# Transformer layer: rotary causal attention and capacity-limited top-2 mixture of experts

A Trainium2 kernel in raw Bass, and a series of changes to it. Each change is traced through the code, then its result is given.

Each engine runs one long stream through an attention phase and then an expert phase. The attention phase is software-pipelined over `b`, four groups `g` and eight slots `u`: PE computes scores twice (`pass1` for the maxima, `pass2` for the exponentials) and fits small pieces into one shared PSUM area `misc`, while vector, scalar and pool do maxima, exponentials, rotary products, layer norm and routing. Tokens are scattered by pool into `tok`, and the expert phase multiplies them by weights that are split into a high and a low part. Batch 8 runs its slots only up to `LATE_FROM`; the remaining slots of batches 8 and 9 are called from the expert phase through `LATE_SLOTS`. All order between engines comes from counted semaphores such as `p1_done`, `pf_out`, `ld_raw`, `w_half` and `w_ready`.

## The inputs

The reference program's inputs, by name, type and shape:

~~~text
L0_attn_x: float32 [8, 512, 256]
L0_attn_Wq: float32 [256, 256]
L0_attn_bq: float32 [256]
L0_attn_Wk: float32 [256, 256]
L0_attn_bk: float32 [256]
L0_attn_Wv: float32 [256, 256]
L0_attn_bv: float32 [256]
L0_attn_Wo: float32 [256, 256]
L0_attn_bo: float32 [256]
L0_ffn_router_w: float32 [256, 8]
L0_ffn_router_b: float32 [8]
L0_ffn_w_c_fc: float32 [8, 256, 1024]
L0_ffn_b_c_fc: float32 [8, 1, 1024]
L0_ffn_w_gate: float32 [8, 256, 1024]
L0_ffn_b_gate: float32 [8, 1, 1024]
L0_ffn_w_c_proj: float32 [8, 1024, 256]
L0_ffn_b_c_proj: float32 [8, 1, 256]
~~~

## The kernel

This version passes the check below. Parts that the changes do not touch are left out, as marked.

~~~python
import concourse.bass as bass
from concourse import mybir
from contextlib import ExitStack
import numpy as np
F32 = mybir.dt.float32
F32R = mybir.dt.float32r
BF16 = mybir.dt.bfloat16
I32 = mybir.dt.int32
ALU = mybir.AluOpType
ACT = mybir.ActivationFunctionType
AXX = mybir.AxisListType.X
P = 128
BATCH, T, C = 8, 512, 256
TT = T // P
CK = C // P
HEADS, DH = 16, 16
GH = 4
NG = HEADS // GH
NP = 4
ZROW = NP * DH
MROW = ZROW + 1
ROWS = MROW + 1
SLOTS = 8
FILLS = 12
E, K, HID = 8, 2, 1024
CAP = int(1.2 * K * T // E)
EROWS = BATCH * CAP
NSLOT = E * EROWS
HK = HID // P
EPS = 1e-5
MASKED = -1e30
RSQRT_MAGIC = float(0x5F3759DF)
THETA = 10000.0
FIRST_LOAD_AT = ((7, 3, 2), (8, 0, 6))
FIRST_SPLIT_AT = ((8, 0, 1), (8, 0, 3), (8, 1, 3))
LATE_FROM = (2, 2)
COS, SIN = 0, T
IDENT = 2 * T
CAUSAL = IDENT + P
LATER = CAUSAL + P
TRI = LATER + P
RANK = TRI + P
NCONST = RANK + E
def wait(eng, sem, n):
    if isinstance(n, int) and n <= 0:
        return
    eng.wait_ge(sem, n)
def wait_apart(eng, sem, n, passed):
    wait(eng, sem, n)
    if not isinstance(n, int):
        eng.sem_inc(passed, 1)
def there(b, first, last):
    return not isinstance(b, int) or first <= b <= last
class Region:
    def __init__(self, nc, place):
        self.nc, (self.at, self.end) = nc, place
    def skip(self, size):
        self.at += size
    def take(self, name, shape, dt=F32):
        offset = self.at
        self.at += int(np.prod(shape[1:])) * (2 if dt == BF16 else 4)
        assert self.at <= self.end
        return self.nc.alloc_sbuf_tensor_at(name, shape, dt, offset=offset, align_bytes=4)[:]
def set_apart(nc, ctx, name, size):
    place = nc.sbuf_base, nc.sbuf_base + size
    ctx.enter_context(nc.sbuf_tensor(name, [P, size // 4], F32))
    assert nc.sbuf_base == place[1]
    return place
def attention_phase(nc, d, rt, block, outer):
    ctx = ExitStack()
    with ctx:
        def sb(name, shape, dt=F32):
            return ctx.enter_context(nc.sbuf_tensor(name, shape, dt))
        def sem(name):
            rt[name] = outer.enter_context(nc.semaphore(name))
            return rt[name]
# ... lines 77 to 87 left out
        ones_bf = kept.take("ones_bf", [P, P], BF16)
        zeros = early.take("zeros", [P, NSLOT * C // P // FILLS])
        wq = early.take("wq", [P, CK, C])
        wk = early.take("wk", [P, CK, C])
# ... lines 92 to 151 left out
        ld_max = sem("ld_max")
        st_zero, st_tok = sem("st_zero"), sem("st_tok")
        made, z_ready = sem("made"), sem("z_ready")
        ld_ones, wr_set = sem("ld_ones"), sem("wr_set")
# ... lines 156 to 164 left out
        o_out, lg_out, pf_out = sem("o_out"), sem("lg_out"), sem("pf_out")
        mv1_done, mv2_done, xn_done, h_done = sem("mv1_done"), sem("mv2_done"), sem("xn_done"), sem("h_done")
        sin_done, rope_done, oh_done, dlt_done, put_done = (sem("sin_done"), sem("rope_done"), sem("oh_done"),
                                                            sem("dlt_done"), sem("put_done"))
        rs1_done, rs2_done = sem("rs1_done"), sem("rs2_done")
        cos_done, hilo_done, xr_done = sem("cos_done"), sem("hilo_done"), sem("xr_done")
        dve_step, newton1, newton2 = sem("dve_step"), sem("newton1"), sem("newton2")
        hilo_half = sem("hilo_half")
        sp_passed, dve_passed, pool_passed = sem("sp_passed"), sem("dve_passed"), sem("pool_passed")
        PIECES = {
            (0, 0): ("M", 0), (0, 1): ("H", 0), (0, 2): ("H", 1), (0, 3): ("A", 0), (0, 4): ("L", 0), (0, 5): ("R", 0),
            (0, 6): ("X", 0), (0, 7): ("X", 1),
            (1, 0): ("M", 0), (1, 1): ("Q", 0), (1, 3): ("A", 0), (1, 4): ("Q", 1), (1, 5): ("F", 0),
            (1, 6): ("Q", 2),
            (2, 0): ("M", 0), (2, 1): ("Q", 3), (2, 3): ("A", 0), (2, 4): ("V", 0), (2, 5): ("T", 0),
            (2, 6): ("T", 1), (2, 7): ("V", 1),
            (3, 0): ("M", 0), (3, 1): ("O", 0), (3, 2): ("O", 1), (3, 3): ("A", 0),
        }
        Q_AT = ((1, 1), (1, 4), (1, 6), (2, 1))
        FIRST = [at for at in sorted(PIECES) if PIECES[at][0] in "XQV"]
        def bank_of(b, g, u):
            return ps[:, FIRST.index((g, u)), :] if isinstance(b, int) and b == -1 else misc
        def piece_there(b, g, kind):
            s = 4 * b + g
            return {
                "M": there(s, 1, 32) if isinstance(b, int) else True,
                "A": there(s, 3, 34) if isinstance(b, int) else True,
                "X": there(b, -1, 6), "Q": there(b, -1, 6), "V": there(b, -1, 6),
                "T": there(b, 1, 8), "O": there(b, 1, 8),
                "H": there(b, 2, 9), "L": there(b, 2, 9), "R": there(b, 2, 9), "F": there(b, 2, 9),
            }[kind]
# ... lines 196 to 209 left out
        def last_piece(b, g, u):
            if isinstance(b, int) and b == -1:
                return None
            keys = sorted(PIECES)
            at = keys.index((g, u))
            for back in range(1, 2 * len(keys)):
                k = at - back
                bb = b if k >= 0 else b - 1
                gg, uu = keys[k % len(keys)]
                kind, n = PIECES[gg, uu]
                if (not isinstance(bb, int) or bb >= -1) and piece_there(bb, gg, kind):
                    if isinstance(bb, int) and bb == -1 and kind not in "XQV":
                        continue
                    return freed(bb, gg, kind, n)
            return None
        def before_late(b):
            return [(g, u) for g in range(NG) for u in range(SLOTS)
                    if not (isinstance(b, int) and b == BATCH) or (g, u) < LATE_FROM]
        @block.sync
        def _(sp):
            def load_x(b):
                wait(sp, xn_done, b)
                sp.dma_start(x_in[:], d["x"][bass.ts(b, T), :].rearrange("(t p) c -> p t c", p=P)).then_inc(ld_x, 16)
            def store_hilo(b, n):
                wait(sp, hilo_done, 4 * b + n + 1)
                dst = rt["qk"][b, n % 2, :, bass.ts(n // 2, P), :]
                sp.dma_start(dst.rearrange("h p t -> p h t"), hilo[:, n].bitcast(F32)).then_inc(st_hilo[n // 2], 16)
            def load_stack(b, g):
                wait_apart(sp, st_hilo[g // 2], 32 * (b + 1), sp_passed)
                wait_apart(sp, p2_done, 16 * (4 * b + g - 3), sp_passed)
                for side, stack, parts in ((0, qst, (0, 1, 0, 1)), (1, kst, (0, 0, 1, 1))):
                    for c, part in enumerate(parts):
                        src = rt["qk"][b, side, part, bass.ts(g, GH * DH), :]
                        sp.dma_start(stack[c * DH:(c + 1) * DH, g].bitcast(F32), src.rearrange("(h d) t -> d h t", d=DH))\
                            .then_inc(ld_stack[g], 16)
            def send_max(b, g):
                s = 4 * b + g
                wait(sp, negmax_out, s)
                wait(sp, p2_done, 16 * (s - 4))
                sp.dma_start(qst[MROW:MROW + 1, (g - 1) % 4].bitcast(F32), negmax[:, (g - 1) % 2, :].bitcast(F32))\
                    .then_inc(ld_max, 16)
            def body_slot(b, g, u):
                if isinstance(b, int) and (b, g, u) in FIRST_LOAD_AT:
                    rt["load_first_weights"](sp, FIRST_LOAD_AT.index((b, g, u)))
                if u == 0 and g == 0 and there(b, 1, 6):
                    load_x(b + 1)
                if u == 0 and g < 3 and there(b, 1, 7):
                    load_stack(b, g + 1)
                if u == 0 and g == 3 and there(b, 0, 6):
                    load_stack(b + 1, 0)
                if u == 1 and piece_there(b, g, "M"):
                    send_max(b, g)
                if (g, u) == (1, 4) and there(b, 1, 8):
                    wait(sp, o_out, 2 * (b - 1))
                    sp.dma_start(xr[:], d["x"][bass.ts(b - 1, T), :].rearrange("(t p) c -> p t c", p=P))\
                        .then_inc(ld_xr, 16)
                if (g, u) in ((1, 7), (2, 2), (2, 4), (3, 1)) and there(b, 0, 6):
                    store_hilo(b + 1, ((1, 7), (2, 2), (2, 4), (3, 1)).index((g, u)))
                if (g, u) == (3, 4) and there(b, 1, 8):
                    wait(sp, o_out, 2 * b)
                    sp.dma_start(rt["x1"][bass.ts(b - 1, T), :].rearrange("(t p) c -> p t c", p=P), x1[:])\
                        .then_inc(st_x1, 16)
            def body(b):
                for g, u in before_late(b):
                    body_slot(b, g, u)
# ... lines 275 to 293 left out
        def _(pe):
# ... lines 295 to 330 left out
            def turn(dst, src_of, n):
                for k in range(n):
                    last = nc.tensor.transpose(dst[:, bass.ts(k, P)], src_of(k), ident)
                return last
            def piece(b, g, u):
                kind, n = PIECES[g, u]
                if not piece_there(b, g, kind):
                    return
                s, misc = 4 * b + g, bank_of(b, g, u)
# ... lines 340 to 375 left out
                elif kind == "H":
                    wait(pe, h_done, b - 1)
                    turn(misc, lambda k: hn[:, k, bass.ts(n, P)], TT).then_inc(hT_done, 1)
                elif kind == "L":
# ... lines 380 to 402 left out
            def body(b):
                for g in range(4):
                    s = 4 * b + g
                    for u in range(SLOTS):
                        if (g, u) not in before_late(b):
                            continue
                        if there(b, 0, 7):
                            pass1(b, g, u)
                        if not isinstance(b, int) or 0 <= s - 2 <= 31:
                            pass2(s - 2, (g - 2) % 4, u)
                        if u in (3, 5, 7) and (not isinstance(b, int) or 0 <= s - 2 <= 31):
                            pv(s - 2, b - (g < 2), (g - 2) % 4, (u - 3) // 2)
                        if u == 1 and (not isinstance(b, int) or 0 <= s - 3 <= 31):
                            pv(s - 3, b - (g < 3), (g - 3) % 4, 3)
                        if (g, u) in PIECES:
# ... lines 418 to 432 left out
        def _(act):
            A = nc.scalar.activation
# ... lines 435 to 443 left out
            def max_out(b, g):
                s = 4 * b + g
                wait(act, maxT_done, s)
                wait(act, p2_done, 16 * (s - 3) + 1)
                A(negmax[:, (g - 1) % 2, :], misc[0:GH, :], ACT.Copy, scale=-1.0).then_inc(negmax_out, 1)
            def body_slot(b, g, u):
                s = 4 * b + g
                if u == 1 and piece_there(b, g, "M"):
                    max_out(b, g)
                if u == 2 and (not isinstance(b, int) or 0 <= s - 3 <= 31):
                    wait(act, pv_done, 4 * (s - 2))
                    wait(act, atT_done, s - 3)
                    A(pv_sb[:], pvb, ACT.Copy).then_inc(pv_out, 1)
                if (g, u) in ((0, 7), (1, 0)) and piece_there(b, g, "X"):
                    n = g
                    wait(act, xT_done, 2 * b + 2 + n + 1)
                    wait(act, v_done, 2 * (b + 1))
                    A(xnT[:, n, :], bank_of(b, 0, 6 + n), ACT.Copy).then_inc(xT_out, 1)
                if (g, u - 1) in Q_AT and piece_there(b, g, "Q"):
                    n = Q_AT.index((g, u - 1))
                    wait(act, qk_done, 4 * b + 4 + n + 1)
                    wait(act, cos_done, 4 * b + 4 + n - 1)
                    wait(act, sin_done, 4 * b + 4 + n - 1)
                    part = 2 * (n % 2) + n // 2
                    A(qk_b[:, n % 2, :], bank_of(b, g, u - 1), ACT.Identity, bias=bqk[:, part:part + 1])\
                        .then_inc(qk_out, 1)
                if (g, u) in ((2, 6), (2, 7)) and piece_there(b, g, "T"):
                    n = u - 6
                    wait(act, oT_done, 2 * b - 2 + n + 1)
                    wait(act, o_done, 2 * (b - 1))
                    A(attnT[:, n, :], misc, ACT.Copy).then_inc(oT_out, 1)
                if (g, u) in ((0, 2), (0, 3)) and there(b, 2, 9):
                    n = u - 2
                    wait(act, hT_done, 2 * (b - 2) + n + 1)
                    A(hT[:, n, :], misc, ACT.Copy).then_inc(hT_out, 1)
                if (g, u) == (0, 5) and there(b, 2, 9):
                    wait(act, lt_done, b - 1)
                    A(lgT[:], misc[:, 0:P], ACT.Copy).then_inc(lt_out, 1)
                if (g, u) == (1, 4) and there(b, 2, 9):
                    wait(act, dlt_done, b - 1)
                    A(ex[:], dlt[:], ACT.Exp).then_inc(ex_done, 1)
                if not isinstance(b, int) or 0 <= s - 2 <= 31:
                    exps(s - 2, u)
            def body(b):
                for g, u in before_late(b):
                    body_slot(b, g, u)
# ... lines 490 to 509 left out
        def _(dve):
            V = nc.vector
            count = [0]
            def settle(steps_per_body, b, k, ins):
                ins.then_inc(dve_step, 1)
                dve.wait_ge(dve_step, (count[0] + k) if isinstance(b, int) else (count[0] + (b - 2) * steps_per_body + k))
            class Chain:
                def __init__(self, b):
                    self.b, self.k = b, 0
                def __call__(self, ins):
                    self.k += 1
                    settle(DVE_STEPS, self.b, self.k, ins)
            def layer_stats(chain, src, stats, mv, done):
                for k in range(TT):
                    ins = V.bn_stats(stats[:, k, :], src[:, k, :])
                chain(ins)
                if not isinstance(chain.b, int):
                    dve.sem_inc(dve_passed, 1)
                for k in range(TT):
                    ins = V.bn_aggr(mv[:, k, :], stats[:, k, :])
                ins.then_inc(done, 1)
            def normalise(dst, src, mv, rs, done):
                for k in range(TT):
                    ins = V.tensor_scalar(dst[:, k, :], src[:, k, :], mv[:, k, 0:1], rs[:, 1, k:k + 1],
                                          ALU.subtract, ALU.mult)
                ins.then_inc(done, 1)
# ... lines 536 to 556 left out
            def probabilities(chain, b):
                wait(dve, ex_done, b - 1)
                pr = rt["prob"][:, bass.ts(b - 2, TT * K)].rearrange("p (t k) -> p t k", k=K)
                chain(V.tensor_scalar(dlt[:], ex[:], 1.0, None, ALU.add))
                chain(V.reciprocal(dlt[:], dlt[:]))
                chain(V.tensor_copy(pr[:, :, 0], dlt[:]))
                chain(V.tensor_tensor(pr[:, :, 1], ex[:], dlt[:], ALU.mult))
            def slots(chain, b, part):
                if part == 0:
                    wait(dve, pf_done, b - 1)
                    V.tensor_tensor(posm[:], misc[:, 0:TT * K * E].rearrange("p (t k e) -> p t k e", t=TT, k=K),
                                    onehot[:], ALU.mult).then_inc(pf_out, 1)
                    return
                dve.wait_ge(pf_out, b - 1)
                chain(V.reduce_sum(pos[:], posm[:], AXX))
                chain(V.tensor_scalar(over[:], pos[:], float(CAP - 1), float(NSLOT), ALU.is_gt, ALU.mult))
                chain(V.tensor_scalar(pos[:], pos[:], float(CAP - 1), base[:, 0:1], ALU.min, ALU.add))
                chain(V.scalar_tensor_tensor(slot_f[:], picked[:].rearrange("p k t -> p t k"), -float(EROWS),
                                             pos[:], ALU.mult, ALU.add))
                chain(V.tensor_copy(rt["slot"][:, bass.ts(b - 2, TT * K)], slot_f[:].rearrange("p t k -> p (t k)")))
                V.tensor_tensor(put_at[:].rearrange("p (t k) -> p t k", k=K), slot_f[:], over[:], ALU.add)\
                    .then_inc(put_done, 1)
                chain(V.tensor_scalar(base[:], base[:], float(CAP), None, ALU.add))
            def body_slot(chain, b, g, u):
# ... lines 581 to 604 left out
                if (g, u) in ((0, 6), (0, 7), (1, 1)) and there(b, 2, 9):
                    route(chain, b, ((0, 6), (0, 7), (1, 1)).index((g, u)))
                if there(b, 0, 7):
                    wait(dve, p1_done, 8 * s + u + 1)
# ... lines 609 to 612 left out
                                 ps[:, S1 + 2 * (u % 2):S1 + 2 * (u % 2) + 2, 0:P * (i + 1)], AXX)\
                        .then_inc(red_done, 1)
                if (g, u) == (0, 0) and there(b, -1, 6):
                    wait(dve, ld_x, 16 * (b + 2))
                    layer_stats(chain, x_in, stats1, mv1, mv1_done)
                if (g, u) == (0, 5) and there(b, -1, 6):
                    wait(dve, rs1_done, b + 2)
                    wait(dve, xT_done, 2 * (b + 1))
                    normalise(xn, x_in, mv1, rs1, xn_done)
                if (g, u) == (2, 6) and there(b, 2, 9):
                    probabilities(chain, b)
                if (g, u) in ((1, 6), (2, 1)) and there(b, 2, 9):
                    slots(chain, b, g - 1)
                if (g, u) in ((1, 3), (1, 6), (2, 0), (2, 5)) and there(b, -1, 6):
                    n = ((1, 3), (1, 6), (2, 0), (2, 5)).index((g, u))
                    wait_apart(dve, qk_out, 4 * b + 4 + n + 1, dve_passed)
                    wait_apart(dve, hilo_done, 4 * b + 4 + n - 1, dve_passed)
                    chain(V.stream_shuffle(rope_s[:, n % 2, :], qk_b[:, n % 2, :], [i ^ 1 for i in range(32)]))
                    V.tensor_tensor(rope_s[:, n % 2, :], rope_s[:, n % 2, :], sin, ALU.mult).then_inc(sin_done, 1)
                if (g, u) in ((1, 4), (1, 7), (2, 1), (2, 7)) and there(b, -1, 6):
                    n = ((1, 4), (1, 7), (2, 1), (2, 7)).index((g, u))
                    wait(dve, sin_done, 4 * b + 4 + n + 1)
                    wait(dve, cos_done, 4 * b + 4 + n + 1)
# ... lines 636 to 645 left out
                if (g, u) == (3, 7) and piece_there(b, g, "O"):
                    wait(dve, rs2_done, b)
                    wait(dve, st_tok, 16 * 8 * (b - 1))
                    wait(dve, hT_done, 2 * (b - 1))
                    normalise(hn, x1, mv2, rs2, h_done)
            def body(b):
                chain = Chain(b)
                for g, u in before_late(b):
                    body_slot(chain, b, g, u)
                    if isinstance(b, int) and (b, g, u) in FIRST_SPLIT_AT:
                        rt["split_first_hi"](dve, FIRST_SPLIT_AT.index((b, g, u)))
                return chain if not there(b, -1, 7) else chain.k
            DVE_STEPS = 4 + 1 + 1 + 11 + 4 + 6 + 4
            chain = Chain(0)
            V.memset(wr[:], 0.0).then_inc(wr_set, 1)
            body_slot(chain, -1, 0, 0)
            chain(V.memset(v_sb[:], 1.0))
            V.memset(ones_bf[:], 1.0).then_inc(made, 1)
            chain(V.memset(base[:], float(E * EROWS)))
            dve.wait_ge(ld_const, 16)
# ... lines 666 to 684 left out
        def _(pool):
            G = nc.gpsimd
            def rsqrt(before, mv, rs, done, newton_step):
                k = [0]
                def step(ins):
                    k[0] += 1
                    ins.then_inc(newton_step, 1)
                    wait_apart(pool, newton_step, NEWTON * before + k[0], pool_passed)
                v, y, a = rs[:, 0, :], rs[:, 1, :], rs[:, 2, :]
                step(G.tensor_scalar(v, mv[:, :, 1], EPS, None, ALU.add))
                step(G.tensor_scalar(y.bitcast(I32), v.bitcast(I32), -0.5, RSQRT_MAGIC, ALU.mult, ALU.add))
                for it in range(3):
                    step(G.tensor_tensor(a, y, y, ALU.mult))
                    step(G.tensor_tensor(a, a, v, ALU.mult))
                    step(G.tensor_scalar(a, a, -0.5, 1.5, ALU.mult, ALU.add))
                    if it < 2:
                        step(G.tensor_tensor(y, y, a, ALU.mult))
                G.tensor_tensor(y, y, a, ALU.mult).then_inc(done, 1)
            SCATTER_AT = ((2, 1), (2, 3), (2, 4), (2, 6))
            NEWTON = 13
            def body_slot(b, g, u):
                s = 4 * b + g
                if (g, u) == (0, 1) and there(b, -1, 6):
                    wait(pool, mv1_done, b + 2)
                    wait_apart(pool, xn_done, b + 1, pool_passed)
                    rsqrt(b + 1, mv1, rs1, rs1_done, newton1)
                if (g, u) == (3, 4) and there(b, 1, 8):
                    wait(pool, mv2_done, b)
                    wait_apart(pool, h_done, b - 1, pool_passed)
                    rsqrt(b - 1, mv2, rs2, rs2_done, newton2)
                if (g, u - 1) in Q_AT and there(b, -1, 6):
                    n = Q_AT.index((g, u - 1))
                    wait(pool, qk_out, 4 * b + 4 + n + 1)
                    wait(pool, rope_done, 4 * b + 4 + n - 1)
                    G.tensor_tensor(rope_c[:, n % 2, :], qk_b[:, n % 2, :], cos, ALU.mult).then_inc(cos_done, 1)
                if (g, u) in ((1, 5), (2, 0), (2, 2), (2, 7)) and there(b, -1, 6):
                    n = ((1, 5), (2, 0), (2, 2), (2, 7)).index((g, u))
                    wait(pool, rope_done, 4 * b + 4 + n + 1)
                    wait_apart(pool, st_hilo[n // 2], 32 * (b + 1), pool_passed)
                    G.tensor_scalar(hilo[:, n, 0, :], rope_s[:, n % 2, :], 1.0, 0.0, ALU.mult, ALU.add)\
                        .then_inc(hilo_half, 1)
                    pool.wait_ge(hilo_half, 4 * b + 4 + n + 1)
                    G.tensor_tensor(hilo[:, n, 1, :], rope_s[:, n % 2, :], hilo[:, n, 0, :].bitcast(F32),
                                    ALU.subtract).then_inc(hilo_done, 1)
                if (g, u) == (2, 1) and there(b, 1, 8):
                    wait(pool, ld_xr, 16 * b)
                    G.tensor_tensor(xr[:], xr[:], bo_all[:].unsqueeze(1).to_broadcast([P, TT, C]), ALU.add)\
                        .then_inc(xr_done, 1)
                if (g, u) in SCATTER_AT and there(b, 2, 9):
                    for n in range(2):
                        scatter(b, 2 * SCATTER_AT.index((g, u)) + n)
            def scatter(b, n):
                if n == 0:
                    wait_apart(pool, put_done, b - 1, pool_passed)
                G.indirect_dma_start(out=rt["tok"], out_offset=bass.IndirectOffsetOnAxis(ap=put_at[:, n:n + 1], axis=0),
                                     in_=hn[:, n // K, :], in_offset=None, bounds_check=NSLOT - 1, oob_is_err=False)\
                    .then_inc(st_tok, 16)
            def fill(n):
                flat = rt["tok"].rearrange("n c -> (n c)").rearrange("(p x) -> p x", p=P)
                pool.wait_ge(z_ready, 1)
                pool.dma_start(flat[:, bass.ts(n, zeros.shape[1])], zeros[:]).then_inc(st_zero, 16)
            def body(b):
                for n, (g, u) in enumerate(before_late(b)):
                    body_slot(b, g, u)
                    if isinstance(b, int) and b < 2 and n % 5 == 0 and n < 30:
                        fill(6 * b + n // 5)
                    if isinstance(b, int) and (b, g, u) in FIRST_SPLIT_AT:
                        rt["split_first_lo"](pool, FIRST_SPLIT_AT.index((b, g, u)))
            pool.dma_start(kst[ZROW:ROWS].rearrange("r g h t -> r (g h t)"),
                          d["rows"][1:2].bitcast(F32R).to_broadcast([2, NG * GH * T])).then_inc(ld_ones, 16)
            pool.dma_start(qst[ZROW:MROW].rearrange("r g h t -> r (g h t)"), d["rows"][0:1].bitcast(F32R))\
                .then_inc(ld_ones, 16)
            G.memset(zeros[:], 0.0).then_inc(z_ready, 1)
            for g, u in ((0, 1), (1, 2), (1, 5), (1, 7), (2, 0), (2, 2), (2, 7)):
                body_slot(-1, g, u)
            body(0)
            body(1)
            pool.wait_ge(st_zero, 16 * FILLS)
            with pool.Fori(2, 7) as b:
                body(b)
# ... lines 765 to 781 left out
def first_weights(nc, d, rt, outer):
    def sem(name):
        rt[name] = outer.enter_context(nc.semaphore(name))
        return rt[name]
# ... lines 786 to 790 left out
    def load_weights(sp, e, j, epar):
        src = d[("wf", "wg", "wp")[j]][e].rearrange("(k p) n -> p k n", p=P)
        dst = raw[:, (3 * epar + j) % 2, :].rearrange("p (k n) -> p k n", k=src.shape[1])
        sp.dma_start(dst, src).then_inc(ld_raw[(3 * epar + j) % 2], 16)
    def load_first_weights(sp, part):
        if part == 0:
            sp.wait_ge(rt["xn_done"], BATCH)
            sp.wait_ge(rt["v_done"], 2 * BATCH)
            sp.wait_ge(rt["v_moved"], BATCH)
            sp.wait_ge(rt["st_zero"], 16 * FILLS)
            for c in range(CK):
                sp.wait_ge(rt[f"st_hilo{c}"], 32 * BATCH)
            load_weights(sp, 0, 0, 0)
            load_weights(sp, 0, 1, 0)
        else:
            sp.wait_ge(w_ready, 1)
            load_weights(sp, 0, 2, 0)
    def split_first_hi(dve, j):
        dve.wait_ge(ld_raw[j % 2], 16 * (j // 2 + 1))
        nc.vector.tensor_copy(w0[0][j], raw[:, j % 2, :]).then_inc(w_half, 1)
    def split_first_lo(pool, j):
        pool.wait_ge(w_half, j + 1)
        nc.gpsimd.tensor_tensor(w0[1][j], raw[:, j % 2, :], w0[0][j].bitcast(F32), ALU.subtract).then_inc(w_ready, 1)
    rt.update(load_weights=load_weights, load_first_weights=load_first_weights,
              split_first_hi=split_first_hi, split_first_lo=split_first_lo)
LATE_SLOTS = {
    "sp": {7: ((8, 3, 4),)},
    "pe": {-2: ((8, 2, 3), (8, 2, 5), (8, 2, 6)), -1: ((8, 3, 1), (8, 3, 2)),
           4: ((9, 0, 1),), 5: ((9, 0, 2),), 6: ((9, 0, 4),), 7: ((9, 0, 5),), 9: ((9, 1, 5),)},
    "act": {-2: ((8, 2, 2), (8, 2, 6), (8, 2, 7)), 4: ((9, 0, 2),), 5: ((9, 0, 3),), 6: ((9, 0, 5),), 9: ((9, 1, 4),)},
    "dve": {-2: ((8, 2, 4),), -1: ((8, 3, 2), (8, 3, 3), (8, 2, 6)), 3: ((8, 3, 7),), 7: ((9, 0, 6),),
            8: ((9, 0, 7), (9, 1, 1)), 9: ((9, 1, 6), (9, 2, 1)), 10: ((9, 2, 6),)},
    "pool": {-1: ((8, 2, 3), (8, 2, 4), (8, 2, 6)), 0: ((8, 3, 4),),
             9: ((9, 2, 1), (9, 2, 3), (9, 2, 4), (9, 2, 6))},
}
def expert_phase(nc, d, rt, block):
    FULL = 3 * P
    BLK = ((0, FULL), (FULL, FULL), (2 * FULL, EROWS - 2 * FULL))
    WMAX = BLK[2][1]
    RING = 12
    NT = tuple(-(-w // P) for _, w in BLK)
    TB = (0, NT[0], NT[0] + NT[1])
    NTE = sum(NT)
    OB = 5
    WP = 2 * HID // 8
    ctx = ExitStack()
    with ctx:
        def sb(name, shape, dt=F32):
            return ctx.enter_context(nc.sbuf_tensor(name, shape, dt))
        def sem(name):
            return ctx.enter_context(nc.semaphore(name))
# ... lines 842 to 844 left out
        w_hi, w_lo = ([rt["w0"][i], [sb(f"wf1_{i}", [P, 2 * HID], F32R), late_g[i], late_p[i]]] for i in range(2))
        b_fc = sb("b_fc", [P, E, HK])
        b_gate = sb("b_gate", [P, E, HK])
        b_proj = sb("b_proj", [P, 2, C])
        rows = sb("rows", [P, 2, 4, C])
# ... lines 850 to 858 left out
        FC, GATE, TURN, PROJ = 0, 2, 4, 6
# ... lines 860 to 868 left out
        LAST = E - 1
        NB = TT * K
# ... lines 871 to 878 left out
        def step_of(e, n):
            return (e - 1, 2) if n < 0 else (e + 1, 0) if n > 2 else (e, n)
        def nth_weights(half, par, j):
            return 3 * half + (3 * par + j) // 2
        def nth_rows(half, par, n):
            return 3 * half + (3 * par + n) // 2
        def real(e):
            return not isinstance(e, int) or 0 <= e < E
        def experts(eng, body):
            body(0, 0)
            with eng.Fori(0, E // 2 - 1) as i:
                body(i, 1)
                body(i + 1, 0)
            body(E // 2 - 1, 1)
        def tiles(n):
            return [(k, min(P, BLK[n][1] - P * k)) for k in range(NT[n])]
        def side(par, n):
            return (3 * par + n) % 2
        def slots_at(name, e, off, size):
            return rt[name][bass.ds(e * EROWS + off, size), :]
        def turns(e, n, hc, at, late_at):
            if isinstance(e, int) and (e, n) == (0, 1):
                return (0, 1) if hc == late_at else ()
            return ((hc - at) // 2,) if hc in (at, at + 2) and real(step_of(e, n + 1)[0]) else ()
        def late_slots(engine, e, c):
            if isinstance(e, int) and e == 0:
                for at in LATE_SLOTS[engine].get(c, ()):
                    rt["late_slot"][engine](*at)
        @block.sync
        def _(sp):
# ... lines 909 to 916 left out
            def load_bias(e, epar):
                sp.dma_start(b_proj[:, epar, :], d["bp"][e].to_broadcast([P, C])).then_inc(ld_bp[epar], 16)
            def store(e, n):
                for k, size in tiles(n):
                    q = TB[n] + k
                    wait(sp, tile_out, NTE * e + q + 1)
                    sp.dma_start(slots_at("o", e, BLK[n][0] + P * k, size), o_sb[0:size, q % OB, :]).then_inc(st_o[q % OB], 16)
            def body(half, par):
                e = 2 * half + par
                for n in range(3):
                    e2, n2 = step_of(e, n + 1)
                    last_rows = isinstance(e, int) and (e, n) == (0, 1)
                    if real(e2) and not last_rows:
                        if not (isinstance(e, int) and 3 * e + n < 1):
                            sp.wait_ge(turned, 2 * (3 * e + n))
                        load_rows(e2, n2, side(par, n + 1))
                    if real(e + 1):
                        sp.wait_ge(w_ready, 3 * e + n + 2)
                        rt["load_weights"](sp, e + 1, n, 1 - par)
                    e0, n0 = step_of(e, n - 1)
                    if real(e0):
                        store(e0, n0)
                    late_slots("sp", e, 8 * n + HK - 1)
                    if last_rows:
                        sp.wait_ge(turned, 2)
                        sp.wait_ge(rt["st_tok"], 16 * NB * BATCH)
                        load_rows(e2, n2, side(par, n + 1))
                    if n == 0 and real(e + 1):
                        load_bias(e + 1, 1 - par)
            sp.wait_ge(rt["pv_done"], 4 * NG * BATCH)
            sp.wait_ge(rt["h_done"], BATCH - 1)
            load_rows(0, 0, 0)
            sp.dma_start(b_fc[:], d["bf"]).then_inc(ld_once, 16)
            sp.dma_start(b_gate[:], d["bg"]).then_inc(ld_once, 16)
            load_bias(0, 0)
            experts(sp, body)
            store(LAST, 2)
            for stored in st_o:
                sp.wait_ge(stored, 16 * NTE // OB * E)
            for stored in st_y:
                sp.wait_ge(stored, 16 * BATCH // len(y))
            sp.wait_ge(rt["st_x1"], 16 * BATCH)
        @block.tensor
        def _(pe):
            mm = nc.tensor.matmul
            def product(out, pairs):
                terms = [(w[0], x[0]) for w, x in pairs] + [(w[1], x[0]) for w, x in pairs] + [(w[0], x[1]) for w, x in pairs]
                for i, (w, x) in enumerate(terms):
                    last = mm(out, w, x, start=(i == 0), stop=(i == len(terms) - 1))
                return last
            def turn(e, half, epar, n, c):
                par = side(epar, n)
                if c == 0:
                    pe.wait_ge(ld_rows[par], 16 * nth_rows(half, epar, n) + 16)
                    if n == 2:
                        pe.wait_ge(ld_tail, 16 * e + 16)
                if not (isinstance(e, int) and 3 * e + n < 1):
                    pe.wait_ge(xl_done, 2 * (3 * e + n - 1) + c + 1)
                for k, size in tiles(n):
# ... lines 976 to 978 left out
            def up(e, n, par, hc):
# ... lines 980 to 985 left out
                for kind, bank, free, done in ((0, FC, fc_out, fc_done), (1, GATE, gated_done, gate_done)):
                    if not (isinstance(e, int) and u < 2):
                        pe.wait_ge(free, u - 1)
                    w = [w_[par][kind][:].rearrange("p (c n) -> p c n", c=CK) for w_ in (w_hi, w_lo)]
# ... lines 990 to 992 left out
            def project(e, n, par):
                if n == 0:
                    pe.wait_ge(w_ready, 3 * e + 3)
                    if isinstance(e, int) and e == 0:
                        pe.wait_ge(rt["pv_out"], NG * BATCH)
                        pe.wait_ge(rt["pf_out"], BATCH)
                for k, size in tiles(n):
                    q = TB[n] + k
                    if not (isinstance(e, int) and NTE * e + q < 2):
                        pe.wait_ge(tile_out, NTE * e + q - 1)
                    if k == 0:
                        pe.wait_ge(al_done, 8 * (3 * e + n) + 8)
                    wh, wl = (w_[par][2][:].rearrange("p (h n) -> p h n", h=HK) for w_ in (w_hi, w_lo))
                    a = [[x[:, (8 * n + hc) % RING, P * k:P * k + size] for x in (ah, al)] for hc in range(HK)]
                    product(ps[0:size, PROJ + q % 2, 0:C],
                            [(a[hc], (wh[:, hc, :], wl[:, hc, :])) for hc in range(HK)]).then_inc(proj_done, 1)
            def body(half, par):
                e = 2 * half + par
                for n in range(3):
                    for hc in range(HK):
                        up(e, n, par, hc)
                        e0, n0 = step_of(e, n - 1)
# ... lines 1015 to 1018 left out
                        for c in turns(e, n, hc, 2, 5):
                            turn(e2, half2, par2, n2, c)
                        late_slots("pe", e, 8 * n + hc)
            late_slots("pe", 0, -2)
            pe.wait_ge(ld_once, 16 * 2)
            turn(0, 0, 0, 0, 0)
            turn(0, 0, 0, 0, 1)
            late_slots("pe", 0, -1)
            experts(pe, body)
            project(E - 1, 2, 1)
# ... lines 1029 to 1040 left out
        def _(act):
            A = nc.scalar.activation
            def silu(e, n, hc):
                u = 8 * (3 * e + n) + hc
                n, hc = (n, hc) if hc >= 0 else ((n - 1) % 3, HK - 1)
                if isinstance(e, int) and u < 0:
                    return
                width = BLK[n][1]
                act.wait_ge(gated_done, u + 1)
                if not (isinstance(e, int) and u < 2):
                    act.wait_ge(al_done, u - 1)
                A(hid[:, hc % 2, 0:width], gated[:, hc % 2, 0:width], ACT.Silu).then_inc(hid_done, 1)
            def body(half, par):
                e = 2 * half + par
                for n in range(3):
                    width = BLK[n][1]
                    for hc in range(HK):
                        u = 8 * (3 * e + n) + hc
                        wait_apart(act, fc_done, u + 1, act_passed)
                        if not (isinstance(e, int) and u < 2):
                            wait_apart(act, gated_done, u - 1, act_passed)
                        A(fc[:, hc % 2, 0:width], ps[:, FC + hc % 2, 0:width], ACT.Identity,
# ... lines 1063 to 1065 left out
                        for c in turns(e, n, hc, 3, 6):
                            split_in(act, e2, n2, side(par, n + 1), c, True)
                        late_slots("act", e, 8 * n + hc)
            late_slots("act", 0, -2)
            act.wait_ge(ld_once, 16 * 2)
            for c in range(CK):
# ... lines 1072 to 1074 left out
            def batch_rows(name, b):
                return name[bass.ts(b, T), :].rearrange("(t p) c -> p t c", p=P)
            def load_y(b):
                act.dma_start(y[b % 4], batch_rows(rt["x1"], b)).then_inc(ld_y[b % 4], 16)
            act.wait_ge(w_ready, 3 * E)
            act.wait_ge(rt["st_x1"], 16 * BATCH)
            for b in range(4):
                load_y(b)
            for b in range(BATCH):
                act.wait_ge(summed, b + 1)
                act.dma_start(batch_rows(d["out"], b), y[b % 4]).then_inc(st_y[b % 4], 16)
# ... lines 1086 to 1089 left out
        def _(dve):
            V = nc.vector
            def hid_hi(e, n, hc):
                u = 8 * (3 * e + n) + hc
                if isinstance(e, int) and u < 0:
                    return
                e, n, hc = (e, n, hc) if hc >= 0 else (*step_of(e, n - 1), HK - 1)
                gone = NTE * e + (TB[n] if hc >= RING - HK else (-NT[2], 0, TB[1])[n])
                if not (isinstance(gone, int) and gone <= 0):
                    dve.wait_ge(proj_done, gone)
                width = BLK[n][1]
                dve.wait_ge(hid_done, u + 1)
                V.tensor_copy(ah[:, (8 * n + hc) % RING, 0:width], hid[:, hc % 2, 0:width]).then_inc(ah_done, 1)
            def hid_lo(n, hc):
                u = 8 * (3 * LAST + n) + hc
                n, hc = (n, hc) if hc >= 0 else (n - 1, HK - 1)
                width, at = BLK[n][1], (8 * n + hc) % RING
                dve.wait_ge(ah_done, u + 1)
# ... lines 1108 to 1165 left out
        def _(pool):
            G = nc.gpsimd
# ... lines 1168 to 1176 left out
            def body(half, par):
                e = 2 * half + par
                for n in range(3 if real(e + 1) else 1):
                    for hc in range(HK):
# ... lines 1181 to 1183 left out
                        if ahead:
                            if isinstance(e, int) and e == 0:
                                if (n, hc) == (0, 0):
                                    pool.wait_ge(rt["pv_done"], 4 * NG * BATCH)
                                if (n, hc) == (1, 0):
                                    pool.wait_ge(rt["o_out"], 2 * BATCH)
                                if (n, hc) == (2, 0):
                                    pool.wait_ge(rt["lt_done"], BATCH)
                                    pool.wait_ge(rt["st_x1"], 16 * BATCH)
                                if (n, hc) == (2, 4):
                                    pool.wait_ge(rt["st_tok"], 16 * NB * BATCH)
                            if hc == 0:
                                pool.wait_ge(ld_raw[(3 * (1 - par) + n) % 2], 16 * nth_weights(half + par, 1 - par, n) + 16)
# ... lines 1197 to 1212 left out
            def stored(q):
                pool.wait_ge(st_o[q % OB], 16 * (NTE // OB * LAST + q // OB + 1))
# ... lines 1215 to 1240 left out
def build(nc, d):
    ctx = ExitStack()
    with ctx:
        def dram(name, shape):
            return nc.dram_tensor(name, shape, F32, kind="Internal").ap()
        rt = {
# ... lines 1247 to 1250 left out
            "slot": ctx.enter_context(nc.sbuf_tensor("slot_all", [P, BATCH * TT * K], I32)),
            "prob": ctx.enter_context(nc.sbuf_tensor("prob_all", [P, BATCH * TT * K], F32)),
# ... lines 1253 to 1255 left out
            "ps": ctx.enter_context(nc.psum_tensor("ps", [P, 8, T], F32)),
# ... lines 1257 to 1262 left out
def kernel(**inputs):
# ... lines 1264 to 1267 left out
    def attn(name):
        return _np.asarray(inputs["L0_attn_" + name])
    def ffn(name):
        return _np.asarray(inputs["L0_ffn_" + name])
# ... lines 1272 to 1285 left out
    d = {k[3:]: nc.dram_tensor(k, v.shape, _mybir.dt.from_np(v.dtype), kind="ExternalInput").ap()
         for k, v in arrays.items()}
    d["out"] = nc.dram_tensor("out_rows", [BATCH * T, C], F32, kind="ExternalOutput").ap()
# ... lines 1289 to 1292 left out
~~~

## The check

Each version is built for the chip and then run in the instruction-level simulator with its race detector on. The run must end, and the outputs must be finite and agree with the reference within bounds. A version can fail by a data race (a PSUM bank conflict among them), a semaphore race, a deadlock, NaN or inf, wrong values, a read of memory that it has not written, or a refusal by the build. The simulator fills memory that was never written with NaN and refuses most reads of bytes that still belong to an earlier tile.

## Change 1, to the kernel above

~~~diff
--- before.py
+++ after.py
@@ -249,8 +249,8 @@
                 sp.dma_start(qst[MROW:MROW + 1, (g - 1) % 4].bitcast(F32), negmax[:, (g - 1) % 2, :].bitcast(F32))\
                     .then_inc(ld_max, 16)
             def body_slot(b, g, u):
-                if isinstance(b, int) and (b, g, u) in FIRST_LOAD_AT:
-                    rt["load_first_weights"](sp, FIRST_LOAD_AT.index((b, g, u)))
+                if (g, u) in ((0, 0), (1, 0)) and not there(b, -1, 7):
+                    rt["load_first_weights"](sp, g)
                 if u == 0 and g == 0 and there(b, 1, 6):
                     load_x(b + 1)
                 if u == 0 and g < 3 and there(b, 1, 7):
@@ -259,7 +259,7 @@
                     load_stack(b + 1, 0)
                 if u == 1 and piece_there(b, g, "M"):
                     send_max(b, g)
-                if (g, u) == (1, 4) and there(b, 1, 8):
+                if (g, u) == (2, 0) and there(b, 1, 8):
                     wait(sp, o_out, 2 * (b - 1))
                     sp.dma_start(xr[:], d["x"][bass.ts(b - 1, T), :].rearrange("(t p) c -> p t c", p=P))\
                         .then_inc(ld_xr, 16)
~~~

On the sync queue, the two parts of `load_first_weights` are issued at slots (0, 0) and (1, 0) of batch 8, and the `xr` load moves from slot (1, 4) to (2, 0). Two things are to be checked: whether `ld_raw` and `w_ready` advance with no circular wait among `sp`, `dve` and `pool`, and whether `ld_xr` can reach `16 * b` before pool's add must complete.

`not there(b, -1, 7)` is true only for an integer `b` outside -1..7, here batch 8, so sp issues part 0 at (8, 0, 0) and part 1 at (8, 1, 0). Part 0 adds 16 to `ld_raw[0]` and `ld_raw[1]`. Vector's split after (8, 0, 1) waits for `ld_raw[0]` at 16 and raises `w_half` to 1; pool's split after its (8, 0, 1) then raises `w_ready` to 1. Part 1 waits for exactly that 1 and brings `ld_raw[0]` to 32, which vector needs only after (8, 1, 3). Between the parts sp has only `send_max(8, 0)`, which follows part 0. Every edge among `sp`, `dve` and `pool` in these slots leads back to an earlier slot or, for pool's waits on vector's splits, to the same slot, and vector waits for no pool work there, so no circle forms among them.

At (2, 0) the `xr` load waits for `o_out` at `2 * (b - 1)`, a count sp already passed at (b-1, 3, 4). Ahead of it stand `store_hilo` at (1, 7), fed by pool's (1, 5), and `load_stack(b, 3)`, needing `p2_done` at 64b, which PE completes in group 1. None of these needs pool's add at (2, 1). Eight loads give `16 * b` for b = 1..8, and (8, 2, 0) and (8, 2, 1) both precede `LATE_FROM`.

Verdict: it passes the check.

Result: the version passed the check.

## Change 2, to the kernel above

~~~diff
--- before.py
+++ after.py
@@ -259,7 +259,7 @@
                     load_stack(b + 1, 0)
                 if u == 1 and piece_there(b, g, "M"):
                     send_max(b, g)
-                if (g, u) == (1, 4) and there(b, 1, 8):
+                if (g, u) == (2, 0) and there(b, 1, 8):
                     wait(sp, o_out, 2 * (b - 1))
                     sp.dma_start(xr[:], d["x"][bass.ts(b - 1, T), :].rearrange("(t p) c -> p t c", p=P))\
                         .then_inc(ld_xr, 16)
@@ -619,10 +619,10 @@
                     wait(dve, rs1_done, b + 2)
                     wait(dve, xT_done, 2 * (b + 1))
                     normalise(xn, x_in, mv1, rs1, xn_done)
-                if (g, u) == (2, 6) and there(b, 2, 9):
+                if (g, u) == (1, 5) and there(b, 2, 9):
                     probabilities(chain, b)
-                if (g, u) in ((1, 6), (2, 1)) and there(b, 2, 9):
-                    slots(chain, b, g - 1)
+                if g == 2 and u in (3, 6) and there(b, 2, 9):
+                    slots(chain, b, u // 6)
                 if (g, u) in ((1, 3), (1, 6), (2, 0), (2, 5)) and there(b, -1, 6):
                     n = ((1, 3), (1, 6), (2, 0), (2, 5)).index((g, u))
                     wait_apart(dve, qk_out, 4 * b + 4 + n + 1, dve_passed)
@@ -652,8 +652,8 @@
                 chain = Chain(b)
                 for g, u in before_late(b):
                     body_slot(chain, b, g, u)
-                    if isinstance(b, int) and (b, g, u) in FIRST_SPLIT_AT:
-                        rt["split_first_hi"](dve, FIRST_SPLIT_AT.index((b, g, u)))
+                    if not there(b, -1, 7) and g == 0 and u in (1, 3, 6):
+                        rt["split_first_hi"](dve, u // 2 - u // 6 * 1)
                 return chain if not there(b, -1, 7) else chain.k
             DVE_STEPS = 4 + 1 + 1 + 11 + 4 + 6 + 4
             chain = Chain(0)
~~~

The change moves the `xr` load to slot (2, 0), `probabilities` to (1, 5), `slots` to (2, 3) and (2, 6), and the third `split_first_hi` to slot (0, 6) of batch 8. Two things are to be checked: whether `pf_out` can free `misc` without vector first needing a later `qk_out`, and whether `LATE_SLOTS` still reaches both parts of `slots` for the last batches.

From batch 0 on, every piece shares `misc`. `last_piece(b, 1, 6)` steps back one key to (1, 5), which is still `("F", 0)`. The reader of F is part 0 of `slots`, whose `tensor_tensor` on `misc` increments `pf_out`, and that part now sits at (2, 3). At b = 2 PE's Q piece at (1, 6) therefore waits for `pf_out` at 1.

PE runs `pass1` ahead of the piece in each slot, so with s = 9 `p1_done` stands at 8 * 9 + 7 = 79 when PE stops. Vector's next slot, (1, 7), waits for 8 * 9 + 7 + 1 = 80. That increment belongs to PE's `pass1` at (1, 7), behind the blocked Q piece, while `pf_out` lies behind vector's (1, 7). The circle is closed. Vector's (2, 0) would also need `qk_out` at 15, which comes from this same Q piece.

`LATE_SLOTS["dve"]` holds neither (8, 2, 3) nor (9, 2, 3), so part 0 would run for b = 2..7 only and `pf_out` would end at 6 against the `BATCH` that `project` waits for. That fault lies in batches 8 and 9; the circle stops the machine at b = 2.

Verdict: it deadlocks.

Result: the version deadlocked.

~~~text
DeadlockException: Deadlock detected!
simulate(): machine quiescent with 6 timeline(s) still parked — deadlock:
  Core 0: PE waits for DVE, DVE waits for PE.
  The program has branches, so an instruction said to be still to come may never run.
  Core 0: PE is stuck at I-1909 (EventSemaphore, just before kernel.py:358): pf_out (Sem151) is 0 and must be >= 1. DVE I-4737 (TensorTensor, kernel.py:567) would add 1, but comes 22 instructions after I-4692, where DVE is stuck; 1 more instruction would add to it.
  Core 0: DVE is stuck at I-4692 (TensorReduce, kernel.py:612): p1_done (Sem122) is 79 and must be >= 80. PE I-1496 (Matmult, kernel.py:307) adds 1 on each pass of its loop, and PE is stuck in that loop at I-1909; 63 more instructions would add to it.
[cut]
~~~

## Change 3, on top of change 1

~~~diff
--- before.py
+++ after.py
@@ -174,9 +174,8 @@
         PIECES = {
             (0, 0): ("M", 0), (0, 1): ("H", 0), (0, 2): ("H", 1), (0, 3): ("A", 0), (0, 4): ("L", 0), (0, 5): ("R", 0),
             (0, 6): ("X", 0), (0, 7): ("X", 1),
-            (1, 0): ("M", 0), (1, 1): ("Q", 0), (1, 3): ("A", 0), (1, 4): ("Q", 1), (1, 5): ("F", 0),
-            (1, 6): ("Q", 2),
-            (2, 0): ("M", 0), (2, 1): ("Q", 3), (2, 3): ("A", 0), (2, 4): ("V", 0), (2, 5): ("T", 0),
+            (1, 0): ("M", 0), (1, 1): ("Q", 0), (1, 3): ("A", 0), (1, 4): ("Q", 1), (1, 6): ("Q", 2),
+            (2, 0): ("M", 0), (2, 1): ("Q", 3), (2, 2): ("F", 0), (2, 3): ("A", 0), (2, 4): ("V", 0), (2, 5): ("T", 0),
             (2, 6): ("T", 1), (2, 7): ("V", 1),
             (3, 0): ("M", 0), (3, 1): ("O", 0), (3, 2): ("O", 1), (3, 3): ("A", 0),
         }
@@ -619,10 +618,10 @@
                     wait(dve, rs1_done, b + 2)
                     wait(dve, xT_done, 2 * (b + 1))
                     normalise(xn, x_in, mv1, rs1, xn_done)
-                if (g, u) == (2, 6) and there(b, 2, 9):
+                if (g, u) == (1, 5) and there(b, 2, 9):
                     probabilities(chain, b)
-                if (g, u) in ((1, 6), (2, 1)) and there(b, 2, 9):
-                    slots(chain, b, g - 1)
+                if g == 2 and u in (3, 6) and there(b, 2, 9):
+                    slots(chain, b, u // 6)
                 if (g, u) in ((1, 3), (1, 6), (2, 0), (2, 5)) and there(b, -1, 6):
                     n = ((1, 3), (1, 6), (2, 0), (2, 5)).index((g, u))
                     wait_apart(dve, qk_out, 4 * b + 4 + n + 1, dve_passed)
@@ -652,8 +651,8 @@
                 chain = Chain(b)
                 for g, u in before_late(b):
                     body_slot(chain, b, g, u)
-                    if isinstance(b, int) and (b, g, u) in FIRST_SPLIT_AT:
-                        rt["split_first_hi"](dve, FIRST_SPLIT_AT.index((b, g, u)))
+                    if not there(b, -1, 7) and g == 0 and u in (1, 3, 6):
+                        rt["split_first_hi"](dve, u // 2 - u // 6 * 1)
                 return chain if not there(b, -1, 7) else chain.k
             DVE_STEPS = 4 + 1 + 1 + 11 + 4 + 6 + 4
             chain = Chain(0)
@@ -700,7 +699,6 @@
                     if it < 2:
                         step(G.tensor_tensor(y, y, a, ALU.mult))
                 G.tensor_tensor(y, y, a, ALU.mult).then_inc(done, 1)
-            SCATTER_AT = ((2, 1), (2, 3), (2, 4), (2, 6))
             NEWTON = 13
             def body_slot(b, g, u):
                 s = 4 * b + g
@@ -726,13 +724,13 @@
                     pool.wait_ge(hilo_half, 4 * b + 4 + n + 1)
                     G.tensor_tensor(hilo[:, n, 1, :], rope_s[:, n % 2, :], hilo[:, n, 0, :].bitcast(F32),
                                     ALU.subtract).then_inc(hilo_done, 1)
-                if (g, u) == (2, 1) and there(b, 1, 8):
+                if (g, u) == (2, 5) and there(b, 1, 8):
                     wait(pool, ld_xr, 16 * b)
                     G.tensor_tensor(xr[:], xr[:], bo_all[:].unsqueeze(1).to_broadcast([P, TT, C]), ALU.add)\
                         .then_inc(xr_done, 1)
-                if (g, u) in SCATTER_AT and there(b, 2, 9):
+                if (2, 7) <= (g, u) < (3, 3) and there(b, 2, 9):
                     for n in range(2):
-                        scatter(b, 2 * SCATTER_AT.index((g, u)) + n)
+                        scatter(b, 2 * (8 * g + u - 23) + n)
             def scatter(b, n):
                 if n == 0:
                     wait_apart(pool, put_done, b - 1, pool_passed)
@@ -748,8 +746,8 @@
                     body_slot(b, g, u)
                     if isinstance(b, int) and b < 2 and n % 5 == 0 and n < 30:
                         fill(6 * b + n // 5)
-                    if isinstance(b, int) and (b, g, u) in FIRST_SPLIT_AT:
-                        rt["split_first_lo"](pool, FIRST_SPLIT_AT.index((b, g, u)))
+                    if not there(b, -1, 7) and g == 0 and u in (1, 3, 6):
+                        rt["split_first_lo"](pool, u // 2 - u // 6 * 1)
             pool.dma_start(kst[ZROW:ROWS].rearrange("r g h t -> r (g h t)"),
                           d["rows"][1:2].bitcast(F32R).to_broadcast([2, NG * GH * T])).then_inc(ld_ones, 16)
             pool.dma_start(qst[ZROW:MROW].rearrange("r g h t -> r (g h t)"), d["rows"][0:1].bitcast(F32R))\
@@ -797,7 +795,7 @@
             sp.wait_ge(rt["xn_done"], BATCH)
             sp.wait_ge(rt["v_done"], 2 * BATCH)
             sp.wait_ge(rt["v_moved"], BATCH)
-            sp.wait_ge(rt["st_zero"], 16 * FILLS)
+            sp.wait_ge(rt["h_done"], BATCH - 1)
             for c in range(CK):
                 sp.wait_ge(rt[f"st_hilo{c}"], 32 * BATCH)
             load_weights(sp, 0, 0, 0)
@@ -814,14 +812,14 @@
     rt.update(load_weights=load_weights, load_first_weights=load_first_weights,
               split_first_hi=split_first_hi, split_first_lo=split_first_lo)
 LATE_SLOTS = {
-    "sp": {7: ((8, 3, 4),)},
-    "pe": {-2: ((8, 2, 3), (8, 2, 5), (8, 2, 6)), -1: ((8, 3, 1), (8, 3, 2)),
-           4: ((9, 0, 1),), 5: ((9, 0, 2),), 6: ((9, 0, 4),), 7: ((9, 0, 5),), 9: ((9, 1, 5),)},
+    "sp": {-1: ((8, 3, 4),)},
+    "pe": {-2: ((8, 2, 2), (8, 2, 3), (8, 2, 5), (8, 2, 6)), -1: ((8, 3, 1), (8, 3, 2)),
+           4: ((9, 0, 1),), 5: ((9, 0, 2),), 6: ((9, 0, 4),), 7: ((9, 0, 5),), 9: ((9, 2, 2),)},
     "act": {-2: ((8, 2, 2), (8, 2, 6), (8, 2, 7)), 4: ((9, 0, 2),), 5: ((9, 0, 3),), 6: ((9, 0, 5),), 9: ((9, 1, 4),)},
-    "dve": {-2: ((8, 2, 4),), -1: ((8, 3, 2), (8, 3, 3), (8, 2, 6)), 3: ((8, 3, 7),), 7: ((9, 0, 6),),
-            8: ((9, 0, 7), (9, 1, 1)), 9: ((9, 1, 6), (9, 2, 1)), 10: ((9, 2, 6),)},
-    "pool": {-1: ((8, 2, 3), (8, 2, 4), (8, 2, 6)), 0: ((8, 3, 4),),
-             9: ((9, 2, 1), (9, 2, 3), (9, 2, 4), (9, 2, 6))},
+    "dve": {-2: ((8, 2, 3), (8, 2, 4), (8, 2, 6)), -1: ((8, 3, 2), (8, 3, 3)), 3: ((8, 3, 7),), 7: ((9, 0, 6),),
+            8: ((9, 0, 7), (9, 1, 1)), 9: ((9, 2, 3), (9, 2, 6)), 10: ((9, 1, 5),)},
+    "pool": {-1: ((8, 2, 5), (8, 2, 7), (8, 3, 0), (8, 3, 1), (8, 3, 2)), 0: ((8, 3, 4),),
+             9: ((9, 2, 7), (9, 3, 0), (9, 3, 1), (9, 3, 2))},
 }
 def expert_phase(nc, d, rt, block):
     FULL = 3 * P
@@ -936,7 +934,6 @@
                     e0, n0 = step_of(e, n - 1)
                     if real(e0):
                         store(e0, n0)
-                    late_slots("sp", e, 8 * n + HK - 1)
                     if last_rows:
                         sp.wait_ge(turned, 2)
                         sp.wait_ge(rt["st_tok"], 16 * NB * BATCH)
@@ -949,6 +946,7 @@
             sp.dma_start(b_fc[:], d["bf"]).then_inc(ld_once, 16)
             sp.dma_start(b_gate[:], d["bg"]).then_inc(ld_once, 16)
             load_bias(0, 0)
+            late_slots("sp", 0, -1)
             experts(sp, body)
             store(LAST, 2)
             for stored in st_o:
~~~

The change moves piece F, `probabilities`, `slots`, pool's `xr` add, the scatters and the third of the first weight splits, rewrites `LATE_SLOTS` to match, and replaces a `st_zero` wait by one on `h_done`. Two things are to be checked: whether every fill's read of `zeros` is ordered before `raw` is loaded, and whether the third `split_first_hi` gets its `ld_raw` count without a circular wait.

Twelve `fill` DMAs read `zeros`, all issued in pool's `body(0)` and `body(1)`, and pool waits for `st_zero` at 192 before `pool.Fori(2, 7)`. Every `rs2_done` increment after body 1's stands behind that wait. Vector's `normalise(hn, ...)` at (7, 3, 7) waits for `rs2_done` at 7 and raises `h_done` to 7, the count part 0 now waits for. All reads of `zeros` thus precede the load of `raw`.

The third split, after (8, 0, 6), needs `ld_raw[0]` at 32. Part 1 at (8, 1, 0) supplies it after `w_ready` 1, which follows from pool's and vector's splits after (8, 0, 1) and part 0 at (8, 0, 0). Nothing in that chain needs vector past (8, 0, 6).

Piece A at (2, 3) follows F and needs `pf_out`. Vector gives it at (2, 3) after `p1_done` `8 * s + 4`, and PE issues that `pass1` ahead of A. `LATE_SLOTS` lists F at (2, 2), `slots` at (2, 3) and (2, 6), and four scatter slots for b = 8 and 9, so `st_tok` reaches 1024. Its sp key -1 matches the new call.

Verdict: it passes the check.

Result: the version passed the check.

## Change 4, to the kernel above

~~~diff
--- before.py
+++ after.py
@@ -936,7 +936,6 @@
                     e0, n0 = step_of(e, n - 1)
                     if real(e0):
                         store(e0, n0)
-                    late_slots("sp", e, 8 * n + HK - 1)
                     if last_rows:
                         sp.wait_ge(turned, 2)
                         sp.wait_ge(rt["st_tok"], 16 * NB * BATCH)
@@ -949,6 +948,7 @@
             sp.dma_start(b_fc[:], d["bf"]).then_inc(ld_once, 16)
             sp.dma_start(b_gate[:], d["bg"]).then_inc(ld_once, 16)
             load_bias(0, 0)
+            late_slots("sp", 0, -1)
             experts(sp, body)
             store(LAST, 2)
             for stored in st_o:
~~~

The change takes the `late_slots("sp", ...)` call out of the expert loop and makes it once, with index -1, just before `experts(sp, body)`. Two things are to be checked: whether the `LATE_SLOTS` entry for `sp` is still reached so that `st_x1` gets its last increment, and whether `o_out` can reach `2 * BATCH` without any DMA that `sp` issues later.

`late_slots` runs the slots in `LATE_SLOTS[engine].get(c, ())`. The sp entry is `{7: ((8, 3, 4),)}`, and key 7 was met by `8 * n + HK - 1` at n = 0 of expert 0. The new call passes -1, for which sp has no key, so it loops over an empty tuple and (8, 3, 4) is never called. `before_late(8)` stops short of (2, 2), so the `x1` store at (3, 4) is issued for b = 1..7 only and `st_x1` ends at 7 * 16 = 112.

In expert 0 pool reaches `(n, hc) == (2, 0)` and waits for `st_x1` at `16 * BATCH` = 128. No instruction left in any stream adds to that semaphore, so pool's stream ends there. Scalar's wait ahead of `load_y` and sp's closing wait ask for the same 128.

`o_out` gets its last two counts from vector's (8, 3, 2) and (8, 3, 3), fed by PE's (8, 3, 1) and (8, 3, 2). PE first needs `ld_once` 32 and the rows of `load_rows(0, 0, 0)`, all issued ahead of the moved call. `o_out` can reach 16, but no store of the eighth `x1` follows it.

Verdict: it deadlocks.

Result: the version deadlocked.

~~~text
DeadlockException: Deadlock detected!
simulate(): machine quiescent with 44 timeline(s) still parked — deadlock:
  core 0 I-10216: parked on SemWait { wait: SyncWait { sync_type: semaphore, id: 192, ant_name: Some("hid_done"), wait_mode: sem_ge_imm, wait_value: Some(18), wait_reg: None }, receive_overhead_ns: 7 }
  core 0 I-10218: parked on DeviceAcquire { device: Engine { engine: DVE, component: WAIT_STAGE }, role: OTHER, parts: DeviceParts { mask: 65535, mode: 0 } }
  core 0 I-10220: parked on DeviceAcquire { device: Engine { engine: DVE, component: WAIT_STAGE }, role: OTHER, parts: DeviceParts { mask: 65535, mode: 0 } }
  core 0 I-10222: parked on DeviceAcquire { device: Engine { engine: DVE, component: WAIT_STAGE }, role: OTHER, parts: DeviceParts { mask: 65535, mode: 0 } }
[cut]
~~~
